# A change to a kernel

A Trainium2 kernel in raw Bass. Each change is traced through the code before it is run; then its result is given, and at the end why.

## The inputs

From the reference program:

~~~python
kernel_name = 'mk_vit_tower_d1_tok_img4096_r4_5c1ca8'
~~~

The reference program's inputs, by name, type and shape:

~~~text
x: float32 [64, 128, 64, 2]
L0_tok_log_dt: float32 [128, 2]
L0_tok_Lambda: float32 [64, 2]
L0_attn_Wq: float32 [1024, 1024]
L0_attn_Wk: float32 [1024, 256]
L0_attn_Wv: float32 [1024, 256]
L0_attn_Wo: float32 [1024, 1024]
L0_ffn_A: float32 [8, 16, 1024]
L0_ffn_B: float32 [8, 1024, 16]
L0_ffn_Wr: float32 [8, 1024]
L0_ffn_br: float32 [8]
~~~

## The kernel

This version passes the check below. Parts that the changes do not touch are left out, as marked.

~~~python
from contextlib import ExitStack
import concourse.bass as bass
import numpy as np
from concourse import mybir
f32 = mybir.dt.float32
f16 = mybir.dt.float16
ALU = mybir.AluOpType
ACT = mybir.ActivationFunctionType
AX = mybir.AxisListType
P = 128
NB = 64
T = 128
D = 1024
NS = 64
H, G, HD = 32, 8, 32
HG = H // G
KC = D // P
NF, R = 8, 16
AW = NF * R + NF
WS = 64.0
INV_WS = 1.0 / WS
LN_EPS = 1e-5
RECIP_EPS = 1e-7
HALF = D // 2
RP = 4
FFN_SCALE = 2.0 * NF
ROPE_BASE = 500000.0
TOPS = 4
QROW = D // TOPS
DIG = 16
SEG = 16
NPOS = DIG + SEG
TOP_ORDER = (0, 2, 1, 3)
LENGTHS = 2 + TOPS
TC = 16
CHUNKS = T // TC
WIN = 4
WINDOWS = T // WIN
PER_CHUNK = TC // WIN
XT = 8
ZR = 4
HR = 3
XR = 3
XWR = 4
LEAD = 3
ON_ACT = 3
MAGIC = 12582912.0
INV_2PI = 0.15915494309189535
TWO_PI_HI = 6.28125
TWO_PI_LO = 2.0 * float(np.pi) - 6.28125
PI_SAFE = 3.1415925
C_IDENT, C_MASK = 0, 128
C_QC, C_QS, C_KC, C_KS = 256, 288, 320, 352
C_POS = 384
C_END = C_POS + NPOS
C_LEN = C_END + 2
C_DEL = C_LEN + LENGTHS
C_RE = C_DEL + LENGTHS
C_IM, C_NRE, C_SIGN = C_RE + 1, C_RE + 2, C_RE + 3
C_N = C_RE + 4
# ... lines 61 to 82 left out
def vit_layer(nc, x, log_dt, lam, wq, wk, wv, wo, aw, bm, br, consts, h0, out):
    with ExitStack() as keep:
        def sbk(name, shape, dt=f32):
            return keep.enter_context(nc.sbuf_tensor(name, shape, dt))
        W = {
            "cst": sbk("cst", [P, C_N]),
            "br_all": sbk("br_all", [P, NF]),
            "wq_hi": sbk("wq_hi", [P, KC, D], f16), "wq_lo": sbk("wq_lo", [P, KC, D], f16),
            "wo_hi": sbk("wo_hi", [P, KC, D], f16), "wo_lo": sbk("wo_lo", [P, KC, D], f16),
            "wkv_hi": sbk("wkv_hi", [P, KC, 512], f16), "wkv_lo": sbk("wkv_lo", [P, KC, 512], f16),
            "aw_hi": sbk("aw_hi", [P, KC, AW], f16), "aw_lo": sbk("aw_lo", [P, KC, AW], f16),
            "bm_hi": sbk("bm_hi", [P, D], f16), "bm_lo": sbk("bm_lo", [P, D], f16),
        }
        s4_stage(nc, x, log_dt, lam, wq, wk, wv, wo, aw, bm, br, consts, h0, W)
        layer_stage(nc, h0, out, W)
V_F, V_X, V_E, V_T, N_PRE = 15, 16, 17, 26, 49
def s4_stage(nc, x, log_dt, lam, wq, wk, wv, wo, aw, bm, br, consts, h0, W):
    with ExitStack() as ctx:
        def sb(name, shape, dt=f32):
            return ctx.enter_context(nc.sbuf_tensor(name, shape, dt))
        def sem(name):
            return ctx.enter_context(nc.semaphore(name))
        def ps(name):
            return ctx.enter_context(nc.psum_tensor(name, [P, 512], f32))
        cst = W["cst"]
        re_row, im_row, neg_re_row, row_sign = (cst[:, c:c + 1] for c in (C_RE, C_IM, C_NRE, C_SIGN))
        z = [sb(f"z{i}", [P, 4, QROW]) for i in range(ZR)]
        xa = [sb(f"xa{i}", [P, XT, NB]) for i in range(XR)]
        xb = [sb(f"xb{i}", [P, XT, NB]) for i in range(XR)]
        xw = [sb(f"xw{i}", [P, WIN, TOPS, NB]) for i in range(XWR)]
        pi = sb("pi", [P, WIN, TOPS, NB])
        expo = sb("expo", [P, T, NPOS])
        theta = sb("theta", [P, TC, NPOS])
        turns = sb("turns", [P, TC, NPOS])
        tab = [sb(f"tab{i}", [P, TC, 2, NPOS]) for i in range(2)]
        hout = [sb(f"hout{i}", [P, 2, HALF]) for i in range(HR)]
        wst = [sb(f"wst{i}", [P, KC * AW]) for i in range(2)]
        top_r = sb("top_r", [P, TOPS, T])
        lam_p = sb("lam_p", [P, 2])
        gt0 = sb("gt0", [P, 1])
        sgn = sb("sgn", [P, 1])
        off = sb("off", [P, 2])
# ... lines 125 to 135 left out
        def part(buf, at, n):
            return buf[:, at:at + n]
        def rows(buf, at, n):
            return buf[:, at:at + n * T].rearrange("p (a t) -> p a t", a=n)
        ldt, dt, tau, dden = part(b0, 0, 2 * T), part(b0, 2 * T, 2 * T), rows(b0, 4 * T, 2), rows(b0, 6 * T, 2)
# ... lines 141 to 166 left out
        pi_done = sem("pi_done")
        xw_done = sem("xw_done")
        z_made = sem("z_made")
        z_sum = sem("z_sum")
        tok_done = sem("tok_done")
        h_copied = sem("h_copied")
        h_sent = [sem(f"h_sent{i}") for i in range(HR)]
        TV, TA, TP = 10, 3, 3
        SUM_AT = (1, 3)
        def summed(g):
            return g // (TC // 2) == CHUNKS - 1 or g % 2 == 1 and g // 2 % PER_CHUNK in SUM_AT
        def sums_before(g):
            return sum(summed(n) for n in range(g))
        PIECES = []
        for k in range(CHUNKS):
            PIECES += [(4 * k + 1, "wq", k, D, 1), (4 * k + 2, "wo", k, D, 1), (4 * k + 3, "wkv", k, 512, 2)]
            if k < 2:
                PIECES.append((4 * k + 4, ("aw", "bm")[k], None, (KC * AW, D)[k], 1))
        SRC = {"wq": (wq,), "wo": (wo,), "wkv": (wk, wv), "aw": (aw,), "bm": (bm,)}
        def loads_until(n):
            return 16 * sum(PIECES[i][4] for i in range(n % 2, n + 1, 2))
        def weight(name, k):
# ... lines 189 to 191 left out
            return t[:, :, :].rearrange("p k n -> p (k n)") if name.startswith("aw") else t[:, :]
        def across(row, k, *shape):
            a = row[:, k * TC:k * TC + TC].unsqueeze(2)
            return a.broadcast_to([P, TC, shape[0]]) if len(shape) == 1 else \
                a.unsqueeze(3).broadcast_to([P, TC, *shape])
        def first_angles(eng, k):
            return eng.tensor_tensor(theta[:, :, :], across(zi, k, NPOS),
                                     pos[:, :].unsqueeze(1).broadcast_to([P, TC, NPOS]), ALU.mult)
        def table_i(eng, k):
            return eng.tensor_tensor(tab[k % 2][:, :, 1, :], expo[:, k * TC:k * TC + TC, :], theta[:, :, :], ALU.mult)
# ... lines 202 to 204 left out
        with nc.Block() as block:
            @block.sync
            def _(sp):
                def load_x(q):
                    slot, toks = q % XR, slice(XT * q, XT * q + XT)
                    if q >= XR:
                        sp.wait_ge(pr_done, 2 * (q - XR) + 2)
                        sp.wait_ge(pi_done, 2 * (q - XR) + 2)
                    sp.dma_start(xa[slot][:, :, :],
                                 x[:, :, toks, :].rearrange("r n t c -> (r n) t c")).then_inc(x_in[slot], 16)
                    for r in range(2):
                        sp.dma_start(xb[slot][r * NS:r * NS + NS, :, :], x[1 - r, :, toks, :]).then_inc(x_in[slot], 16)
                def load_weight(n):
                    _, name, k, width, _ = PIECES[n]
                    if n >= 2:
                        sp.wait_ge(w_lo, n - 1)
                    at = 0
                    for src in SRC[name]:
                        piece = src if k is None else src[k * P:k * P + P, :]
                        sp.dma_start(wst[n % 2][:, at:at + piece.shape[1]], piece).then_inc(w_in[n % 2], 16)
                        at += piece.shape[1]
                def store(g):
                    sp.wait_ge(h_copied, 2 * g + 2)
                    for j in range(2):
                        sp.dma_start(h0[:, 2 * g:2 * g + 2, HALF * j:HALF * j + HALF],
                                     hout[g % HR][NB * j:NB * j + NB, :, :]).then_inc(h_sent[g % HR], 16)
                sp.dma_start(ldt, log_dt.rearrange("t r -> (t r)").partition_broadcast(P)).then_inc(small_in, 16)
                for r in range(2):
                    sp.dma_start(lam_p[r * NS:(r + 1) * NS, :], lam).then_inc(small_in, 16)
                sp.dma_start(cst[:, :], consts).then_inc(small_in, 16)
                sp.dma_start(W["br_all"][:, :], br.partition_broadcast(P)).then_inc(small_in, 16)
                load_x(0)
                load_x(1)
                load_weight(0)
                load_weight(1)
                load_x(2)
                sent = 2
                for w in range(WINDOWS):
                    if w % 2 == 1 and w // 2 + 3 < T // XT:
                        load_x(w // 2 + 3)
                    store(2 * w)
                    while sent < len(PIECES) and PIECES[sent - 2][0] <= w:
                        load_weight(sent)
                        sent += 1
                    store(2 * w + 1)
                for i in range(HR):
                    sp.wait_ge(h_sent[i], 32 * len(range(i, T // 2, HR)))
            @block.gpsimd
            def _(pool):
                def add(w):
                    pool.wait_ge(pr_done, w + 1)
                    pool.wait_ge(pi_done, w + 1)
                    xw_w = xw[w % XWR]
                    nc.gpsimd.tensor_tensor(xw_w[:, :, :, :], xw_w[:, :, :, :], pi[:, :, :, :],
                                            ALU.add).then_inc(xw_done, 1)
                pool.wait_ge(pre_v, N_PRE)
                for w in range(WINDOWS):
                    k, at = (w - 1) // PER_CHUNK, (w - 1) % PER_CHUNK
                    if w >= 1 and k + 1 < CHUNKS:
                        lows = sum(piece[0] < w - 1 for piece in PIECES)
                        if at in (0, 2, 3) and lows:
                            pool.wait_ge(w_lo, lows)
                        if at == 0:
                            pool.wait_ge(tab_v, TV * k + 10)
                            first_angles(nc.gpsimd, k + 1).then_inc(tab_p, 1)
                        if at == 2:
                            pool.wait_ge(tab_a, TA * (k + 1) + 2)
                            pool.wait_ge(z_made, k * (TC // 2))
                            table_i(nc.gpsimd, k + 1).then_inc(tab_p, 1)
                        if at == 3:
                            pool.wait_ge(tab_v, TV * (k + 1) + 7)
                            pool.wait_ge(tab_p, TP * (k + 1) + 2)
                            digits_m1(nc.gpsimd, k + 1).then_inc(tab_p, 1)
                    add(w)
            @block.scalar
            def _(act):
                A = nc.scalar
                def sines(k):
                    act.wait_ge(tab_v, TV * k + 5)
                    A.activation(half[:, :, :], theta[:, :, :], ACT.Sin, scale=0.5).then_inc(tab_a, 1)
                    act.wait_ge(tab_a, TA * k + 1)
                    A.activation(theta[:, :, :], theta[:, :, :], ACT.Sin).then_inc(tab_a, 1)
                    A.activation(half[:, :, :], half[:, :, :], ACT.Square).then_inc(tab_a, 1)
                def products(w, e):
                    q, slot = w // 2, w // 2 % XR
                    if e == 0:
                        act.wait_ge(x_in[slot], 48 * (q // XR + 1))
                        if w >= XWR:
                            act.wait_ge(tok_done, WIN * (w - XWR) + WIN)
                    t = WIN * w + e
                    for c in range(TOPS):
                        last = A.activation(xw[w % XWR][:, e, c, :], xa[slot][:, t % XT, :], ACT.Copy,
                                            scale=top_r[:, c, t:t + 1])
                    if e == ON_ACT - 1:
                        last.then_inc(pr_done, 1)
                def evict(t):
                    g = t // 2
                    act.wait_ge(tok_done, t + 1)
                    if t % 2 == 0 and g >= HR:
                        act.wait_ge(h_sent[g % HR], 32 * (g // HR))
                    A.activation(hout[g % HR][:, t % 2, :], hps[t % 4][:, :], ACT.Copy).then_inc(h_copied, 1)
                def weight_hi(n):
                    _, name, k, width, _ = PIECES[n]
                    act.wait_ge(w_in[n % 2], loads_until(n))
                    A.activation(weight(name + "_hi", k), wst[n % 2][:, 0:width], ACT.Copy, scale=WS).then_inc(w_hi, 1)
                act.wait_ge(small_in, 80)
                A.activation(dt, ldt, ACT.Exp).then_inc(pre_a, 1)
                act.wait_ge(pre_v, V_F)
                A.activation(sy, pf, ACT.Sin).then_inc(pre_a, 1)
                A.activation(hy, pf, ACT.Sin, scale=0.5).then_inc(pre_a, 1)
                sines(0)
                act.wait_ge(pre_v, V_X)
                A.activation(tau, xr[:, 0:2, :], ACT.Tanh, scale=0.5).then_inc(pre_a, 1)
                A.activation(mag, xr[:, 2:LENGTHS, :], ACT.Exp).then_inc(pre_a, 1)
                act.wait_ge(pre_v, V_E)
                for toks in (slice(0, TC), slice(TC, T)):
                    A.activation(expo[:, toks, :], expo[:, toks, :], ACT.Exp).then_inc(pre_a, 1)
                act.wait_ge(pre_v, V_T)
                for w in range(LEAD):
                    for e in range(ON_ACT):
                        products(w, e)
                for w in range(WINDOWS):
                    k = w // PER_CHUNK
                    if w % PER_CHUNK == 1 and k + 1 < CHUNKS:
                        sines(k + 1)
                    for e in range(WIN):
                        if e < ON_ACT and w + LEAD < WINDOWS:
                            products(w + LEAD, e)
                        evict(WIN * w + e)
                    for n, piece in enumerate(PIECES):
                        if piece[0] == w + 1:
                            weight_hi(n)
            @block.vector
            def _(dve):
                V = nc.vector
                steps = [0]
                def step(*instructions):
                    for ins in instructions:
                        ins.then_inc(pre_v, 1)
                    steps[0] += len(instructions)
                    dve.wait_ge(pre_v, steps[0])
                def angles(k):
# ... lines 347 to 350 left out
                    dve.wait_ge(tab_v, TV * k + 1)
                    V.tensor_scalar(turns[:, :, :], turns[:, :, :], MAGIC, None, ALU.subtract).then_inc(tab_v, 1)
                    dve.wait_ge(tab_v, TV * k + 2)
                    V.scalar_tensor_tensor(theta[:, :, :], turns[:, :, :], -TWO_PI_HI, theta[:, :, :],
# ... lines 355 to 361 left out
                def tables(k):
                    dve.wait_ge(tab_a, TA * k + 3)
                    dve.wait_ge(pre_a, 7 if k else 6)
                    V.tensor_scalar(half[:, :, :], half[:, :, :], -2.0, 1.0, ALU.mult, ALU.add).then_inc(tab_v, 1)
                    if k == 0:
# ... lines 367 to 430 left out
                step(V.tensor_scalar(zr[:, :], dt_v[:, :, 0], lam_p[:, 0:1], None, ALU.mult),
                     V.tensor_scalar(zi[:, :], dt_v[:, :, 1], lam_p[:, 1:2], None, ALU.mult))
                def lengthened(row):
                    return (row[:, :].unsqueeze(1).broadcast_to([P, LENGTHS, T]),
                            length[:, :].unsqueeze(2).broadcast_to([P, LENGTHS, T]))
# ... lines 436 to 509 left out
            def _(pe):
                for w in range(WINDOWS):
                    pe.wait_ge(xw_done, w + 1)
                    for g in (2 * w, 2 * w + 1):
                        pe.wait_ge(z_made, g + 1)
                        if summed(g):
                            pe.wait_ge(z_sum, sums_before(g) + 1)
                        parts = 1 if summed(g) else 2
                        for t in (2 * g, 2 * g + 1):
                            if t >= 4:
                                pe.wait_ge(h_copied, t - 3)
                            for i in range(2):
                                for m in range(parts):
                                    last = pe.matmul(hps[t % 4][:, QROW * i:QROW * i + QROW],
                                                     xw[w % XWR][:, t % WIN, 2 * i:2 * i + 2, :],
                                                     z[g % ZR][:, 2 * (t % 2) + m, :],
                                                     start=(m == 0), stop=(m == parts - 1))
                            last.then_inc(tok_done, 1)
def layer_stage(nc, h0, out, W):
    with ExitStack() as ctx:
        def sb(name, shape, dt=f32):
            return ctx.enter_context(nc.sbuf_tensor(name, shape, dt))
        def sem(name):
            return ctx.enter_context(nc.semaphore(name))
        def ps(name):
            return ctx.enter_context(nc.psum_tensor(name, [P, 512], f32))
        cst = W["cst"]
        ident = cst[:, C_IDENT:C_IDENT + P]
        mask = cst[:, C_MASK:C_MASK + P]
        h_ln = sb("h_ln", [P, D])
        h_res = sb("h_res", [P, D])
        xn = sb("xn", [P, D])
        xs = [sb(f"xs{i}", [P, 2, D], f16) for i in range(2)]
        xt = [sb(f"xt{i}", [P, 2 * KC, P], f16) for i in range(2)]
        x2t = sb("x2t", [P, 2 * KC, P], f16)
        bn = [sb(f"bn{i}", [P, 12]) for i in range(2)]
        mv = [sb(f"mv{i}", [P, 2]) for i in range(2)]
        nrm = [sb(f"nrm{i}", [P, 8]) for i in range(2)]
        rt_c = sb("rt_c", [P, 512])
        rt_s = sb("rt_s", [P, 512])
# ... lines 550 to 561 left out
        pr = [sb(f"pr{i}", [P, HG * P]) for i in range(2)]
        rsum = [sb(f"rsum{i}", [P, HG]) for i in range(2)]
        rinv = [sb(f"rinv{i}", [P, HG]) for i in range(2)]
        p16 = [sb(f"p16{i}", [P, 2 * HG * P], f16) for i in range(2)]
        pt = [sb(f"pt{i}", [P, 2 * HG, P], f16) for i in range(RP)]
        ctx_t = [sb(f"ctx_t{i}", [P, 2 * G, P], f16) for i in range(2)]
        h1 = [sb(f"h1{i}", [P, D]) for i in range(2)]
        z8 = sb("z8", [P, NF])
        e8 = sb("e8", [P, NF])
        w8 = sb("w8", [P, NF])
        s8 = sb("s8", [P, 4])
        ls = sb("ls", [P, P])
        ls_hi = sb("ls_hi", [P, P], f16)
        ls_lo = sb("ls_lo", [P, P], f16)
        h2 = sb("h2", [P, D])
        s_ps = [ps(f"s_ps{i}") for i in range(2)]
        pv_ps, pa, pb, pc, pd, tx = (ps(n) for n in ("pv_ps", "pa", "pb", "pc", "pd", "tx"))
        ln_in = sem("ln_in")
        res_in = sem("res_in")
        out_sent = sem("out_sent")
        xth_in = sem("xth_in")
        xtl_in = sem("xtl_in")
        x2t_in = sem("x2t_in")
        qt_in = [sem(f"qt_in{i}") for i in range(2)]
# ... lines 586 to 599 left out
        ln_x = [sem(f"ln_x{i}") for i in range(2)]
        xh_done = [sem(f"xh_done{i}") for i in range(2)]
        xl_done = [sem(f"xl_done{i}") for i in range(2)]
# ... lines 603 to 611 left out
        ln_v = [sem(f"ln_v{i}") for i in range(2)]
        kv_used = sem("kv_used")
        q_used = sem("q_used")
# ... lines 615 to 626 left out
        def has(b):
            return not isinstance(b, int) or 0 <= b < NB
        def reached(eng, s, per, b, k=0):
            if isinstance(b, int):
                if b < 0 or per * b + k == 0:
                    return
                if b >= NB:
                    b, k = NB, 0
            eng.wait_ge(s, per * b + k)
        def landed(eng, b, g):
            reached(eng, pt_in[g % RP], 16 * (G // RP), b, 16 * (g // RP + 1))
        def group(i, s):
            return (i - 1, s + G) if s < 0 else (i + 1, s - G) if s >= G else (i, s)
        def bodies(eng, body):
            for i in range(-3, NB + 3):
                body(i, i % 2)
        with nc.Block() as block:
            @block.sync
            def _(sp):
                def row(ap, b):
                    return ap[bass.ds(b, 1), :, :].rearrange("b t d -> (b t) d")
                def load_ln(b):
                    if not has(b):
                        return
                    reached(sp, xl_done[0], 2, b)
                    sp.dma_start(h_ln[:, :], row(h0, b)).then_inc(ln_in, 16)
                def load_res(b):
                    if not has(b):
                        return
                    reached(sp, h1_done, 2, b)
                    sp.dma_start(h_res[:, :], row(h0, b)).then_inc(res_in, 16)
                def store(b):
                    if not has(b):
                        return
                    reached(sp, h2_done, 2, b, 2)
                    sp.dma_start(row(out, b), h2[:, :]).then_inc(out_sent, 16)
                def x_high_transpose(b, odd):
                    if not has(b):
# ... lines 665 to 667 left out
                    reached(sp, kv_done, 1, b - 2, 1)
                    sp.dma_start_transpose(xt[odd][:, 0:KC, :], xs[0][:, 0, :]).then_inc(xth_in, 16)
                def x_low_transpose(b, odd):
                    if not has(b):
# ... lines 672 to 674 left out
                    reached(sp, kv_done, 1, b - 2, 1)
                    sp.dma_start_transpose(xt[odd][:, KC:, :], xs[0][:, 1, :]).then_inc(xtl_in, 16)
                def x2_transpose(b):
                    if not has(b):
# ... lines 679 to 681 left out
                    sp.dma_start_transpose(x2t[:, :, :],
                                           xs[1][:, :, :].rearrange("p a d -> p (a d)")).then_inc(x2t_in, 16)
                def q_transpose(b, half):
                    if not has(b):
# ... lines 686 to 692 left out
                def k_transpose(b, half):
                    if not has(b):
                        return
                    reached(sp, kd_done, 1, b, 1)
                    reached(sp, s_done, G, b - 1, G // 2 * (half + 1))
                    groups = slice(G // 2 * half, G // 2 * (half + 1))
                    sp.dma_start_transpose(kt[:, groups, :],
                                           ks[:, groups, :, :, :].rearrange("p g a b d -> p (g a b d)")
                                           ).then_inc(kt_in[half], 16)
                def p_transpose(b, g):
                    if not has(b):
                        return
                    reached(sp, pl_done, G, b, g + 1)
                    pb_, pg = group(b, g - RP)
                    reached(sp, pv_done, G // 4, pb_, pg // 4 + 1)
                    sp.dma_start_transpose(pt[g % RP][:, :, :], p16[g % 2][:, :]).then_inc(pt_in[g % RP], 16)
                def body(i, odd):
# ... lines 710 to 721 left out
                    x_low_transpose(i + 2, odd)
                    q_transpose(i + 1, 0)
                    p_transpose(i, 4)
                    p_transpose(i, 5)
                    k_transpose(i + 1, 0)
                    store(i - 3)
                bodies(sp, body)
                sp.wait_ge(out_sent, 16 * NB)
            @block.tensor
            def _(pe):
                def products(bank, x, name, cols, k0, k1):
                    w_hi, w_lo = W[name + "_hi"], W[name + "_lo"]
                    for k in range(k0, k1):
                        pe.matmul(bank, x[:, k, :], w_hi[:, k, cols], start=(k == 0), stop=False)
                        pe.matmul(bank, x[:, k, :], w_lo[:, k, cols], start=False, stop=False)
                        last = pe.matmul(bank, x[:, KC + k, :], w_hi[:, k, cols], start=False, stop=(k == KC - 1))
                    return last
                def x_products(b, bank, x, name, cols, j0, j1):
                    w_hi, w_lo = W[name + "_hi"], W[name + "_lo"]
                    for n in range(3 * j0, 3 * j1):
                        if n == 0:
                            reached(pe, xth_in, 16, b, 16)
                        if n == 2 * KC:
                            reached(pe, xtl_in, 16, b, 16)
                        k, w = (n // 2, (w_hi, w_lo)[n % 2]) if n < 2 * KC else (n - 2 * KC, w_hi)
                        last = pe.matmul(bank, x[:, k if n < 2 * KC else KC + k, :], w[:, k, cols],
                                         start=(n == 0), stop=(n == 3 * KC - 1))
                    return last
# ... lines 750 to 774 left out
                    last.then_inc(pv_done, 1)
                def kv(b, odd, k0, k1):
                    if not has(b):
                        return
                    if k0 == 0:
                        reached(pe, h1_done, 2, b - 3, 1)
                    last = x_products(b, pa[:, :], xt[odd], "wkv", slice(0, 512), k0, k1)
                    if k1 == KC:
                        last.then_inc(kv_done, 1)
                def q_half(b, odd, half, k0, k1):
                    if not has(b):
                        return
                    if k0 == 0 and half == 0:
                        reached(pe, h1_done, 2, b - 3, 2)
                    if k0 == 0 and half == 1:
                        reached(pe, q_used, 2, b - 1, 2)
                    last = x_products(b, (pb, pc)[half][:, :], xt[odd], "wq",
                                      slice(512 * half, 512 * half + 512), k0, k1)
                    if k1 == KC:
                        last.then_inc(q_done, 1)
                def wo_half(b, odd, half, k0, k1):
                    if not has(b):
                        return
                    if k0 == 0 and half == 0:
                        reached(pe, kv_used, 1, b + 2, 1)
                    if k0 == 0 and half == 1:
# ... lines 801 to 807 left out
                def low(b):
# ... lines 809 to 811 left out
                    reached(pe, x2t_in, 16, b, 16)
                    products(pd[:, 0:AW], x2t, "aw", slice(0, AW), 0, KC).then_inc(low_done, 1)
                def ls_transpose(b):
                    if not has(b):
# ... lines 816 to 819 left out
                def out_half(b, half):
# ... lines 821 to 825 left out
                    pe.matmul(bank[:, :], ls_hi[:, :], W["bm_lo"][:, cols], start=False, stop=False)
                    pe.matmul(bank[:, :], ls_lo[:, :], W["bm_hi"][:, cols], start=False, stop=True).then_inc(out_done, 1)
                def body(i, odd):
                    kv(i + 1, 1 - odd, 5, 7)
# ... lines 830 to 873 left out
            def _(act):
                A = nc.scalar
# ... lines 876 to 884 left out
                def p_high(b, g):
# ... lines 886 to 889 left out
                    landed(act, pb_, pg)
                    A.activation(p16[g % 2][:, 0:HG * P], pr[g % 2][:, :], ACT.Copy).then_inc(ph_done, 1)
                def ctx_high(b, m, odd):
                    if not has(b):
# ... lines 894 to 897 left out
                    A.activation(ctx_t[odd][:, 4 * m:4 * m + 4, :], pv_ps[:, :].rearrange("p (g q) -> p g q", g=4),
                                 ACT.Copy).then_inc(ctxh_done, 1)
                def norm_root(w, b):
                    if not has(b):
                        return
                    reached(act, ln_v[w], 8, b, 4)
                    A.activation(nrm[w][:, 1:2], nrm[w][:, 0:1], ACT.Ln).then_inc(ln_y[w], 1)
                    reached(act, ln_y[w], 2, b, 1)
                    A.activation(nrm[w][:, 2:3], nrm[w][:, 1:2], ACT.Exp, scale=-0.5).then_inc(ln_y[w], 1)
                def norm_apply(w, b, odd):
                    if not has(b):
                        return
                    reached(act, ln_v[w], 8, b, 8)
                    if w:
                        reached(act, xl_done[1], 2, b)
                    dst, src = (xn, h1[odd]) if w else (h_ln, h_ln)
                    A.activation(dst[:, :], src[:, :], ACT.Identity, bias=nrm[w][:, 6:7],
                                 scale=nrm[w][:, 5:6]).then_inc(ln_x[w], 1)
                def x_high(w, b):
                    if not has(b):
                        return
                    reached(act, ln_x[w], 1, b, 1)
                    reached(act, (xth_in, x2t_in)[w], 16, b)
                    A.activation(xs[w][:, 0, :], (h_ln, xn)[w][:, :], ACT.Copy).then_inc(xh_done[w], 1)
                def q_high_a(b):
                    if not has(b):
                        return
                    reached(act, q_sum, 2, b, 1)
                    reached(act, qt_in[0], 16, b)
                    A.activation(qs[:, 0:16, 0, 0, :], qr[:, :].rearrange("p (h d) -> p h d", d=HD),
                                 ACT.Copy).then_inc(qh_done, 1)
                def q_high_b(b):
                    if not has(b):
# ... lines 931 to 933 left out
                    A.activation(qs[:, 16:32, 0, 0, :], qr[:, :].rearrange("p (h d) -> p h d", d=HD),
                                 ACT.Copy).then_inc(qh_done, 1)
                def k_high(b):
                    if not has(b):
# ... lines 938 to 941 left out
                    A.activation(ks[:, :, 0, 0, :], kr[:, :].rearrange("p (h d) -> p h d", d=HD),
                                 ACT.Copy).then_inc(kh_done, 1)
                def v_high(b, odd):
                    if not has(b):
                        return
                    reached(act, kv_used, 1, b, 1)
                    reached(act, pv_done, G // 4, b - 1)
                    A.activation(v_hi[odd][:, :], vf[:, :], ACT.Copy).then_inc(vh_done, 1)
                def router_exp(b):
                    if not has(b):
# ... lines 952 to 955 left out
                def ls_high(b):
# ... lines 957 to 959 left out
                    reached(act, out_done, 2, b)
                    A.activation(ls_hi[:, :], tx[:, 0:P], ACT.Copy).then_inc(lsh_done, 1)
                def body(i, odd):
                    norm_apply(0, i + 2, None)
# ... lines 964 to 995 left out
            def _(dve):
                V = nc.vector
                def mask_min(b, g):
                    if not has(b):
                        return
                    reached(dve, s_done, G, b, g + 1)
                    pb_, pg = group(b, g - 2)
                    reached(dve, pl_done, G, pb_, pg + 1)
                    for j in range(HG):
                        cols = slice(j * P, (j + 1) * P)
                        V.tensor_tensor_reduce(pr[g % 2][:, cols], s_ps[g % 2][:, cols],
                                               mask, 1.0, 3e38, ALU.add, ALU.min,
                                               smin[g % 2][:, j:j + 1]).then_inc(masked, 1)
                def reciprocals(b, g):
                    if not has(b):
                        return
                    reached(dve, exp_done, G, b, g + 1)
                    V.reciprocal(rinv[g % 2][:, :], rsum[g % 2][:, :]).then_inc(rinv_done, 1)
                def ctx_low(b, m, odd):
                    if not has(b):
                        return
                    reached(dve, ctxh_done, G // 4, b, m + 1)
                    V.tensor_tensor(ctx_t[odd][:, G + 4 * m:G + 4 * m + 4, :],
                                    pv_ps[:, :].rearrange("p (g q) -> p g q", g=4),
                                    ctx_t[odd][:, 4 * m:4 * m + 4, :], ALU.subtract).then_inc(ctxl_done, 1)
                def norm_half(w, src, b, half):
                    V.bn_stats(bn[w][:, 6 * half:6 * half + 6], src[:, 512 * half:512 * half + 512]).then_inc(ln_v[w], 1)
                def norm_stats(w, b):
                    reached(dve, ln_v[w], 8, b, 2)
                    V.bn_aggr(mv[w][:, :], bn[w][:, :]).then_inc(ln_v[w], 1)
                    reached(dve, ln_v[w], 8, b, 3)
                    V.tensor_scalar(nrm[w][:, 0:1], mv[w][:, 1:2], LN_EPS, None, ALU.add).then_inc(ln_v[w], 1)
                def norm_refine(w, b):
                    if not has(b):
                        return
                    v, y, a, c, scale, shift = (nrm[w][:, n:n + 1] for n in (0, 2, 3, 4, 5, 6))
                    reached(dve, ln_y[w], 2, b, 2)
                    V.scalar_tensor_tensor(a, y, v, y, ALU.mult, ALU.mult).then_inc(ln_v[w], 1)
                    reached(dve, ln_v[w], 8, b, 5)
                    V.tensor_scalar(c, a, -0.5, 1.5, ALU.mult, ALU.add).then_inc(ln_v[w], 1)
                    reached(dve, ln_v[w], 8, b, 6)
                    V.tensor_tensor(scale, y, c, ALU.mult).then_inc(ln_v[w], 1)
                    reached(dve, ln_v[w], 8, b, 7)
                    V.scalar_tensor_tensor(shift, mv[w][:, 0:1], -1.0, scale, ALU.mult, ALU.mult).then_inc(ln_v[w], 1)
                def norm1_stats(b):
                    if not has(b):
                        return
                    dve.wait_ge(ln_in, 16 * b + 16)
                    norm_half(0, h_ln, b, 0)
                    norm_half(0, h_ln, b, 1)
                    norm_stats(0, b)
                def x_low(w, b, half):
                    if not has(b):
                        return
                    reached(dve, xh_done[w], 1, b, 1)
                    if w == 0:
                        reached(dve, xtl_in, 16, b)
                    cols = slice(HALF * half, HALF * half + HALF)
                    V.tensor_tensor(xs[w][:, 1, cols], (h_ln, xn)[w][:, cols], xs[w][:, 0, cols],
                                    ALU.subtract).then_inc(xl_done[w], 1)
                def rotate(cos_part, sin_part, src, n, at_c, at_s):
                    x4 = src.rearrange("p (h a d) -> p h a d", h=n, a=2)
                    c = cst[:, at_c:at_c + HD].unsqueeze(1).broadcast_to([P, n, HD])
                    V.tensor_tensor(cos_part.rearrange("p (h d) -> p h d", d=HD),
                                    src.rearrange("p (h d) -> p h d", d=HD), c, ALU.mult)
                    y4 = sin_part.rearrange("p (h a d) -> p h a d", h=n, a=2)
                    for a in range(2):
                        sn = cst[:, at_s + a * HD // 2:at_s + (a + 1) * HD // 2]
                        last = V.tensor_tensor(y4[:, :, a, :], x4[:, :, 1 - a, :],
                                               sn.unsqueeze(1).broadcast_to([P, n, HD // 2]), ALU.mult)
                    return last
                def kv_rotate(b):
                    if not has(b):
                        return
                    reached(dve, kv_done, 1, b, 1)
                    reached(dve, vl_done, 1, b)
                    reached(dve, k_sum, 1, b)
                    V.tensor_scalar(vf[:, :], pa[:, G * HD:], INV_WS, None, ALU.mult)
                    rotate(kt_c[:, :], kt_s[:, :], pa[:, 0:G * HD], G, C_KC, C_KS).then_inc(kv_used, 1)
                def q_rotate(b, half):
                    if not has(b):
                        return
                    reached(dve, q_done, 2, b, half + 1)
                    reached(dve, q_sum, 2, b, half)
                    rotate(rt_c[:, :], rt_s[:, :], (pb, pc)[half][:, :], H // 2, C_QC, C_QS).then_inc(q_used, 1)
                def q_double(b, half):
                    if not has(b):
                        return
                    reached(dve, qh_done, 2, b, half + 1)
                    reached(dve, ql_done, 2, b, half + 1)
                    part = qs[:, 16 * half:16 * half + 16, :, :, :].rearrange("p h a b d -> p h a (b d)")
                    V.tensor_copy(part[:, :, 1, :], part[:, :, 0, :]).then_inc(qd_done, 1)
# ... lines 1088 to 1124 left out
                def router_weights(b):
                    if not has(b):
                        return
                    reached(dve, low_e, 1, b, 1)
                    V.reciprocal(s8[:, 2:3], s8[:, 1:2]).then_inc(low_v, 1)
                    reached(dve, low_v, 5, b, 3)
                    V.tensor_scalar(w8[:, :], e8[:, :], s8[:, 2:3], FFN_SCALE * INV_WS, ALU.mult, ALU.mult).then_inc(low_v, 1)
                    reached(dve, low_v, 5, b, 4)
                    V.tensor_tensor(ls[:, :].rearrange("p (h r) -> p h r", r=R),
                                    pd[:, 0:P].rearrange("p (h r) -> p h r", r=R),
                                    w8[:, :].unsqueeze(2).broadcast_to([P, NF, R]), ALU.mult).then_inc(low_v, 1)
                def ls_low(b):
                    if not has(b):
                        return
                    reached(dve, lsh_done, 1, b, 1)
                    V.tensor_tensor(ls_lo[:, :], tx[:, 0:P], ls_hi[:, :], ALU.subtract).then_inc(lsl_done, 1)
                def body(i, odd):
                    x_low(1, i - 2, 1)
                    mask_min(i, 3)
                    reciprocals(i, 2)
                    x_low(0, i + 2, 1)
                    reciprocals(i, 3)
                    ctx_low(i - 1, 1, 1 - odd)
                    ls_low(i - 3)
                    mask_min(i, 4)
                    mask_min(i, 5)
                    reciprocals(i, 4)
# ... lines 1152 to 1162 left out
                    reciprocals(i, 6)
                    router_max(i - 2)
                    reciprocals(i, 7)
                    norm_refine(1, i - 1)
                    router_weights(i - 2)
                    norm_refine(0, i + 3)
                    mask_min(i + 1, 0)
                    mask_min(i + 1, 1)
                    q_double(i + 1, 1)
                    reciprocals(i + 1, 0)
                    x_low(1, i - 1, 0)
                    ctx_low(i, 0, odd)
                    reciprocals(i + 1, 1)
                    kv_rotate(i + 2)
                    q_rotate(i + 2, 0)
                    mask_min(i + 1, 2)
                    x_low(0, i + 3, 0)
                bodies(dve, body)
            @block.gpsimd
            def _(pool):
                def normalise(b, g):
                    if not has(b):
                        return
# ... lines 1186 to 1254 left out
_INS = ['x', 'log_dt', 'lam', 'wq', 'wk', 'wv', 'wo', 'aw', 'bm', 'br', 'consts']
def laid_out(i):
    a, b = i['L0_ffn_A'], i['L0_ffn_B']
    down = np.concatenate([a.reshape(NF * R, D), i['L0_ffn_Wr']], 0)
    return {
        'x': i['x'].transpose(3, 2, 1, 0),
        'log_dt': i['L0_tok_log_dt'], 'lam': i['L0_tok_Lambda'],
        'wq': i['L0_attn_Wq'], 'wk': i['L0_attn_Wk'], 'wv': i['L0_attn_Wv'], 'wo': i['L0_attn_Wo'],
        'aw': down.reshape(AW, KC, P).transpose(2, 1, 0).reshape(P, KC * AW),
        'bm': b.transpose(0, 2, 1).reshape(NF * R, D),
        'br': i['L0_ffn_br'], 'consts': constants(),
    }
def kernel(**inputs):
    import concourse.bacc as bacc
    from concourse.bass_utils import run_bass_kernel_spmd
    nc = bacc.Bacc("TRN2", target_bir_lowering=False, num_devices=1)
    laid = laid_out({name: np.asarray(a) for name, a in inputs.items()})
    arrays, args = {}, []
    for name in _INS:
        arrays[name] = np.ascontiguousarray(laid[name])
        args.append(nc.dram_tensor(name, arrays[name].shape, f32, kind="ExternalInput").ap())
    h0 = nc.dram_tensor("h0", (NB, T, D), f32).ap()
    out = nc.dram_tensor("out", (NB, T, D), f32, kind="ExternalOutput").ap()
    vit_layer(nc, *args, h0, out)
    r = run_bass_kernel_spmd(nc, [arrays], core_ids=[0])
    return r.results[0]["out"]
~~~

## The check

Each version is built for the chip and then run in the instruction-level simulator with its race detector on. The run must end, and the outputs must be finite and agree with the reference within bounds. A version can fail by a data race, a semaphore race, a deadlock, NaN or inf, wrong values, a read of memory that it has not written, or a refusal by the build. The simulator fills memory that was never written with NaN and refuses most reads of bytes that still belong to an earlier tile.

## Change 1, to the kernel above

~~~diff
--- before.py
+++ after.py
@@ -93,10 +93,16 @@
             "aw_hi": sbk("aw_hi", [P, KC, AW], f16), "aw_lo": sbk("aw_lo", [P, KC, AW], f16),
             "bm_hi": sbk("bm_hi", [P, D], f16), "bm_lo": sbk("bm_lo", [P, D], f16),
         }
-        s4_stage(nc, x, log_dt, lam, wq, wk, wv, wo, aw, bm, br, consts, h0, W)
-        layer_stage(nc, h0, out, W)
+        for i in range(HR):
+            W[f"rows{i}"] = sbk(f"rows{i}", [P, 2, HALF])
+        for i in range(2):
+            W[f"h_ln{i}"] = sbk(f"h_ln{i}", [P, D])
+        h_sent = [keep.enter_context(nc.semaphore(f"h_sent{i}")) for i in range(HR)]
+        ln_in = [keep.enter_context(nc.semaphore(f"ln_in{i}")) for i in range(2)]
+        s4_stage(nc, x, log_dt, lam, wq, wk, wv, wo, aw, bm, br, consts, h0, W, h_sent, ln_in)
+        layer_stage(nc, h0, out, W, h_sent, ln_in)
 V_F, V_X, V_E, V_T, N_PRE = 15, 16, 17, 26, 49
-def s4_stage(nc, x, log_dt, lam, wq, wk, wv, wo, aw, bm, br, consts, h0, W):
+def s4_stage(nc, x, log_dt, lam, wq, wk, wv, wo, aw, bm, br, consts, h0, W, h_sent, ln_in):
     with ExitStack() as ctx:
         def sb(name, shape, dt=f32):
             return ctx.enter_context(nc.sbuf_tensor(name, shape, dt))
@@ -115,7 +121,7 @@
         theta = sb("theta", [P, TC, NPOS])
         turns = sb("turns", [P, TC, NPOS])
         tab = [sb(f"tab{i}", [P, TC, 2, NPOS]) for i in range(2)]
-        hout = [sb(f"hout{i}", [P, 2, HALF]) for i in range(HR)]
+        hout = [W[f"rows{i}"] for i in range(HR)]
         wst = [sb(f"wst{i}", [P, KC * AW]) for i in range(2)]
         top_r = sb("top_r", [P, TOPS, T])
         lam_p = sb("lam_p", [P, 2])
@@ -170,7 +176,6 @@
         z_sum = sem("z_sum")
         tok_done = sem("tok_done")
         h_copied = sem("h_copied")
-        h_sent = [sem(f"h_sent{i}") for i in range(HR)]
         TV, TA, TP = 10, 3, 3
         SUM_AT = (1, 3)
         def summed(g):
@@ -223,6 +228,14 @@
                         piece = src if k is None else src[k * P:k * P + P, :]
                         sp.dma_start(wst[n % 2][:, at:at + piece.shape[1]], piece).then_inc(w_in[n % 2], 16)
                         at += piece.shape[1]
+                def sent(g):
+                    for i in range(HR):
+                        sp.wait_ge(h_sent[i], 32 * len(range(i, g + 1, HR)))
+                def first_rows(g):
+                    sp.wait_ge(h_copied, 2 * g + 2)
+                    for j in range(2):
+                        sp.dma_start(W["h_ln0"][2 * g:2 * g + 2, HALF * j:HALF * j + HALF],
+                                     hout[g % HR][NB * j:NB * j + 1, :, :]).then_inc(ln_in[0], 16)
                 def store(g):
                     sp.wait_ge(h_copied, 2 * g + 2)
                     for j in range(2):
@@ -238,17 +251,23 @@
                 load_weight(0)
                 load_weight(1)
                 load_x(2)
-                sent = 2
+                loaded = 2
                 for w in range(WINDOWS):
                     if w % 2 == 1 and w // 2 + 3 < T // XT:
                         load_x(w // 2 + 3)
                     store(2 * w)
-                    while sent < len(PIECES) and PIECES[sent - 2][0] <= w:
-                        load_weight(sent)
-                        sent += 1
-                    store(2 * w + 1)
-                for i in range(HR):
-                    sp.wait_ge(h_sent[i], 32 * len(range(i, T // 2, HR)))
+                    while loaded < len(PIECES) and PIECES[loaded - 2][0] <= w:
+                        load_weight(loaded)
+                        loaded += 1
+                    if w < WINDOWS - 1:
+                        store(2 * w + 1)
+                    if w == WINDOWS - 2:
+                        first_rows(T // 2 - 3)
+                        sent(T // 2 - 4)
+                        sp.dma_start(W["h_ln0"][0:T - 6, :],
+                                     h0[0:1, 0:T - 6, :].rearrange("b t d -> (b t) d")).then_inc(ln_in[0], 16)
+                first_rows(T // 2 - 2)
+                store(T // 2 - 1)
             @block.gpsimd
             def _(pool):
                 def add(w):
@@ -334,6 +353,10 @@
                     for n, piece in enumerate(PIECES):
                         if piece[0] == w + 1:
                             weight_hi(n)
+                act.wait_ge(h_copied, T)
+                for j in range(2):
+                    act.dma_start(W["h_ln0"][T - 2:T, HALF * j:HALF * j + HALF],
+                                  hout[(T // 2 - 1) % HR][NB * j:NB * j + 1, :, :]).then_inc(ln_in[0], 16)
             @block.vector
             def _(dve):
                 V = nc.vector
@@ -525,7 +548,7 @@
                                                      z[g % ZR][:, 2 * (t % 2) + m, :],
                                                      start=(m == 0), stop=(m == parts - 1))
                             last.then_inc(tok_done, 1)
-def layer_stage(nc, h0, out, W):
+def layer_stage(nc, h0, out, W, h_sent, ln_in):
     with ExitStack() as ctx:
         def sb(name, shape, dt=f32):
             return ctx.enter_context(nc.sbuf_tensor(name, shape, dt))
@@ -536,7 +559,7 @@
         cst = W["cst"]
         ident = cst[:, C_IDENT:C_IDENT + P]
         mask = cst[:, C_MASK:C_MASK + P]
-        h_ln = sb("h_ln", [P, D])
+        h_ln = [W[f"h_ln{i}"] for i in range(2)]
         h_res = sb("h_res", [P, D])
         xn = sb("xn", [P, D])
         xs = [sb(f"xs{i}", [P, 2, D], f16) for i in range(2)]
@@ -565,7 +588,7 @@
         p16 = [sb(f"p16{i}", [P, 2 * HG * P], f16) for i in range(2)]
         pt = [sb(f"pt{i}", [P, 2 * HG, P], f16) for i in range(RP)]
         ctx_t = [sb(f"ctx_t{i}", [P, 2 * G, P], f16) for i in range(2)]
-        h1 = [sb(f"h1{i}", [P, D]) for i in range(2)]
+        h1 = [W[f"rows{i}"][:, :, :].rearrange("p t l -> p (t l)") for i in range(2)]
         z8 = sb("z8", [P, NF])
         e8 = sb("e8", [P, NF])
         w8 = sb("w8", [P, NF])
@@ -573,10 +596,9 @@
         ls = sb("ls", [P, P])
         ls_hi = sb("ls_hi", [P, P], f16)
         ls_lo = sb("ls_lo", [P, P], f16)
-        h2 = sb("h2", [P, D])
+        h2 = W["rows2"][:, :, :].rearrange("p t l -> p (t l)")
         s_ps = [ps(f"s_ps{i}") for i in range(2)]
         pv_ps, pa, pb, pc, pd, tx = (ps(n) for n in ("pv_ps", "pa", "pb", "pc", "pd", "tx"))
-        ln_in = sem("ln_in")
         res_in = sem("res_in")
         out_sent = sem("out_sent")
         xth_in = sem("xth_in")
@@ -646,10 +668,10 @@
                 def row(ap, b):
                     return ap[bass.ds(b, 1), :, :].rearrange("b t d -> (b t) d")
                 def load_ln(b):
-                    if not has(b):
-                        return
-                    reached(sp, xl_done[0], 2, b)
-                    sp.dma_start(h_ln[:, :], row(h0, b)).then_inc(ln_in, 16)
+                    if not has(b) or b == 0:
+                        return
+                    reached(sp, xl_done[0], 2, b - 1)
+                    sp.dma_start(h_ln[b % 2][:, :], row(h0, b)).then_inc(ln_in[b % 2], 16)
                 def load_res(b):
                     if not has(b):
                         return
@@ -725,6 +747,8 @@
                     p_transpose(i, 5)
                     k_transpose(i + 1, 0)
                     store(i - 3)
+                for i in range(HR):
+                    sp.wait_ge(h_sent[i], 32 * len(range(i, T // 2, HR)))
                 bodies(sp, body)
                 sp.wait_ge(out_sent, 16 * NB)
             @block.tensor
@@ -778,6 +802,8 @@
                         return
                     if k0 == 0:
                         reached(pe, h1_done, 2, b - 3, 1)
+                        if b < 3:
+                            reached(pe, kv_used, 1, b - 1, 1)
                     last = x_products(b, pa[:, :], xt[odd], "wkv", slice(0, 512), k0, k1)
                     if k1 == KC:
                         last.then_inc(kv_done, 1)
@@ -786,6 +812,8 @@
                         return
                     if k0 == 0 and half == 0:
                         reached(pe, h1_done, 2, b - 3, 2)
+                        if b < 3:
+                            reached(pe, q_used, 2, b - 1, 1)
                     if k0 == 0 and half == 1:
                         reached(pe, q_used, 2, b - 1, 2)
                     last = x_products(b, (pb, pc)[half][:, :], xt[odd], "wq",
@@ -905,20 +933,25 @@
                     reached(act, ln_y[w], 2, b, 1)
                     A.activation(nrm[w][:, 2:3], nrm[w][:, 1:2], ACT.Exp, scale=-0.5).then_inc(ln_y[w], 1)
                 def norm_apply(w, b, odd):
-                    if not has(b):
+                    if not has(b) or w == 0 and b == 0:
                         return
                     reached(act, ln_v[w], 8, b, 8)
                     if w:
                         reached(act, xl_done[1], 2, b)
-                    dst, src = (xn, h1[odd]) if w else (h_ln, h_ln)
+                    dst, src = (xn, h1[odd]) if w else (h_ln[b % 2], h_ln[b % 2])
                     A.activation(dst[:, :], src[:, :], ACT.Identity, bias=nrm[w][:, 6:7],
                                  scale=nrm[w][:, 5:6]).then_inc(ln_x[w], 1)
                 def x_high(w, b):
                     if not has(b):
                         return
+                    if w == 0 and b == 0:
+                        reached(act, ln_v[0], 8, 0, 8)
+                        A.activation(xs[0][:, 0, :], h_ln[0][:, :], ACT.Identity, bias=nrm[0][:, 6:7],
+                                     scale=nrm[0][:, 5:6]).then_inc(xh_done[0], 1)
+                        return
                     reached(act, ln_x[w], 1, b, 1)
                     reached(act, (xth_in, x2t_in)[w], 16, b)
-                    A.activation(xs[w][:, 0, :], (h_ln, xn)[w][:, :], ACT.Copy).then_inc(xh_done[w], 1)
+                    A.activation(xs[w][:, 0, :], (h_ln[b % 2], xn)[w][:, :], ACT.Copy).then_inc(xh_done[w], 1)
                 def q_high_a(b):
                     if not has(b):
                         return
@@ -1030,20 +1063,25 @@
                         return
                     v, y, a, c, scale, shift = (nrm[w][:, n:n + 1] for n in (0, 2, 3, 4, 5, 6))
                     reached(dve, ln_y[w], 2, b, 2)
-                    V.scalar_tensor_tensor(a, y, v, y, ALU.mult, ALU.mult).then_inc(ln_v[w], 1)
+                    V.tensor_scalar(a, y, v, y, ALU.mult, ALU.mult).then_inc(ln_v[w], 1)
                     reached(dve, ln_v[w], 8, b, 5)
                     V.tensor_scalar(c, a, -0.5, 1.5, ALU.mult, ALU.add).then_inc(ln_v[w], 1)
                     reached(dve, ln_v[w], 8, b, 6)
-                    V.tensor_tensor(scale, y, c, ALU.mult).then_inc(ln_v[w], 1)
+                    V.tensor_scalar(scale, y, c, None, ALU.mult).then_inc(ln_v[w], 1)
                     reached(dve, ln_v[w], 8, b, 7)
-                    V.scalar_tensor_tensor(shift, mv[w][:, 0:1], -1.0, scale, ALU.mult, ALU.mult).then_inc(ln_v[w], 1)
+                    V.tensor_scalar(shift, mv[w][:, 0:1], scale, -1.0, ALU.mult, ALU.mult).then_inc(ln_v[w], 1)
                 def norm1_stats(b):
                     if not has(b):
                         return
-                    dve.wait_ge(ln_in, 16 * b + 16)
-                    norm_half(0, h_ln, b, 0)
-                    norm_half(0, h_ln, b, 1)
+                    dve.wait_ge(ln_in[b % 2], 16 * (b // 2) + (16 if b % 2 else 112))
+                    norm_half(0, h_ln[b % 2], b, 0)
+                    norm_half(0, h_ln[b % 2], b, 1)
                     norm_stats(0, b)
+                def first_apply():
+                    reached(dve, ln_v[0], 8, 0, 8)
+                    V.tensor_scalar(xn[:, :], h_ln[0][:, :], nrm[0][:, 5:6], nrm[0][:, 6:7],
+                                    ALU.mult, ALU.add).then_inc(ln_x[0], 1)
+                    reached(dve, ln_x[0], 1, 0, 1)
                 def x_low(w, b, half):
                     if not has(b):
                         return
@@ -1051,7 +1089,7 @@
                     if w == 0:
                         reached(dve, xtl_in, 16, b)
                     cols = slice(HALF * half, HALF * half + HALF)
-                    V.tensor_tensor(xs[w][:, 1, cols], (h_ln, xn)[w][:, cols], xs[w][:, 0, cols],
+                    V.tensor_tensor(xs[w][:, 1, cols], (h_ln[b % 2], xn)[w or b == 0][:, cols], xs[w][:, 0, cols],
                                     ALU.subtract).then_inc(xl_done[w], 1)
                 def rotate(cos_part, sin_part, src, n, at_c, at_s):
                     x4 = src.rearrange("p (h a d) -> p h a d", h=n, a=2)
@@ -1142,7 +1180,8 @@
                     x_low(1, i - 2, 1)
                     mask_min(i, 3)
                     reciprocals(i, 2)
-                    x_low(0, i + 2, 1)
+                    if i >= 0:
+                        x_low(0, i + 2, 1)
                     reciprocals(i, 3)
                     ctx_low(i - 1, 1, 1 - odd)
                     ls_low(i - 3)
@@ -1166,6 +1205,8 @@
                     norm_refine(1, i - 1)
                     router_weights(i - 2)
                     norm_refine(0, i + 3)
+                    if i == -3:
+                        first_apply()
                     mask_min(i + 1, 0)
                     mask_min(i + 1, 1)
                     q_double(i + 1, 1)
@@ -1173,10 +1214,14 @@
                     x_low(1, i - 1, 0)
                     ctx_low(i, 0, odd)
                     reciprocals(i + 1, 1)
+                    if i < -1:
+                        x_low(0, i + 3, 0)
+                        x_low(0, i + 3, 1)
                     kv_rotate(i + 2)
                     q_rotate(i + 2, 0)
                     mask_min(i + 1, 2)
-                    x_low(0, i + 3, 0)
+                    if i >= -1:
+                        x_low(0, i + 3, 0)
                 bodies(dve, body)
             @block.gpsimd
             def _(pool):
@@ -1267,7 +1312,7 @@
 def kernel(**inputs):
     import concourse.bacc as bacc
     from concourse.bass_utils import run_bass_kernel_spmd
-    nc = bacc.Bacc("TRN2", target_bir_lowering=False, num_devices=1)
+    nc = bacc.Bacc("TRN2", target_bir_lowering=False, num_devices=1, dynamic_dma_scratch_size=1024)
     laid = laid_out({name: np.asarray(a) for name, a in inputs.items()})
     arrays, args = {}, []
     for name in _INS:
~~~

### Trace

1. Hunks in order.
 - `vit_layer`: `rows0..2`, `h_ln0..1`, `h_sent` and `ln_in` are now held over both stages.
 - s4: `hout` aliases `rows`, and the local `h_sent` goes.
 - SP in s4: new `sent` and `first_rows`, the counter renamed `loaded`, a bulk load into `h_ln0`, a later `store(63)`, and the final `h_sent` waits removed.
 - ACT in s4: two DMAs into `h_ln0[126:128]`.
 - Layer: `h_ln` doubled, `h1` and `h2` alias `rows`, `load_ln` skips b=0, and `h_sent` waits stand before the bodies.
 - PE: extra `kv_used` and `q_used` waits for b<3.
 - ACT: b=0 skips `norm_apply` and has its own `x_high`.
 - DVE: `tensor_scalar` forms, `first_apply`, and moved `x_low(0, ...)`.
 - Builder: `dynamic_dma_scratch_size=1024`.

2. Does every row of `h_ln0` get written? WINDOWS=32 and T//2=64. At w=30 SP issues `store(60)`, `store(61)`, then `first_rows(61)` (rows 122,123), then `sent(60)`, then the bulk load of rows 0..121 (groups 0..60). At w=31 it issues `store(62)`; then come `first_rows(62)` (rows 124,125) and `store(63)`. ACT fills rows 126,127. Each partition pair 0 and 64 of `hout` supplies the two column halves of sequence 0. All 128 rows are covered once.

3. Is the bulk load behind its stores? `sent(60)` waits for 32*21=672 on slot 0, and 32*20=640 on slots 1 and 2. Slot 1 also has store 61 in flight, so could its partial increments replace those of store 58? `store(61)` first waits for `h_copied` 124, and the evict of token 122 waits for `h_sent[1]` at 32*(61//3)=640. Store 58 had therefore fully landed before store 61 was issued. Slot 2 has no store 62 yet, and slot 0 ends at 60. The Trainium skill's DMA page warns of exactly such shared semaphores; the evict wait closes this one.

4. `ln_in[0]` for b=0: 32 (group 61) + 16 (bulk) + 32 (group 62) + 32 (ACT) = 112. `norm1_stats(0)` waits for 112. For b=2 the value is 16+112=128; for b=1 it is 16, and for b=3 it is 32. Could `load_ln(2)` add to the first 112? It waits `xl_done[0]` >= 2, reached only after x_low of b=0, which follows the 112. Load 3 waits for 4, after b=1. Neither can fill an earlier wait.

5. Is a `hout` slot overwritten under the new readers? Group 63 uses slot 0 behind store 60 (672). Slots 1 and 2 are not rewritten in s4. ACT's DMA waits `h_copied` 128, its own 128 evicts, so it reads finished data. `sent` as a function no longer collides with the counter, because the counter is now `loaded`.

6. The removed s4 waits let DMAs run past the Block. Their memory and semaphores live in `keep`, so the layer cannot allocate over them. SP waits for h_sent totals 22*32, 21*32 and 21*32 before any body, hence before `load_ln(1)`, `load_res(0)` and every transpose. Writes of `h1` or `h2` follow PE products, which wait for `xth_in` from SP. The reads counted on `ln_in[0]` are complete at 112, before that chain starts. The residual code is left out, but that chain stands in printed `x_products`.

7. Space: s4 grows by the two `h_ln` tensors, 8192 bytes per partition. The layer swaps h1 and h2 (12288) for rows (12288) and gains one `h_ln`, 4096 bytes. The scratch reduction gives back 15 KiB if the default is the 16 KiB the Trainium skill's SBUF page names. All printed DMAs issue from SP or ACT, and the ring carveout serves the GpSimd path. Growth fits.

8. b=0 normalisation. `first_apply` waits for ln_v[0]=8, writes `xn`, and increments ln_x[0] to 1. `x_high(0,0)` waits for 8, writes xs[0] high from `h_ln[0]` with the same scale and bias, and increments xh_done[0]. `x_low` selects index `w or b == 0`: True gives `xn` for b=0, False gives `h_ln` for later b, and w=1 gives `xn`. The difference is formed against an fp32 value written under that name. DVE waits for ln_x[0] >= 1 before reading it.
 Could ACT satisfy that 1 with b=1? `norm_apply(0,1)` waits for ln_v[0]=16, whose last increment comes from `norm_refine(0,1)` in DVE body -2, later on that queue. ACT's `x_high(0,1)` waits for 2, needing both.

9. `xn` reuse: `norm_apply(1,0)` writes it once ln_v[1] is 8, which DVE raises in body 1. The b=0 x_low reads are in body -3, and later DVE work waits on data derived from them. `nrm[0]` columns 5 and 6 are rewritten by `norm_refine(0,1)`, after x_low(0,0) waited for xh_done[0] >= 1, so ACT's read is over.

10. `h_ln` reuse: load b waits xl_done[0] >= 2*(b-1), meaning block b-2 is finished. x_low itself waited on x_high, so ACT's reads are done too. Last trip b=63: waits for 124, blocks 0..61.

11. x_low schedule. Body -3 does both halves of b=0, body -2 both halves of b=1, body -1 half 0 of b=2, body 0 half 1 of b=2 and half 0 of b=3. Body 61 ends with no block 64. Each half occurs once, in order, so the xl_done counts hold.

12. Does the move create a cycle? In body -2 DVE now needs xh_done[0]=2 and xtl_in=16 before `kv_rotate(0)`. xtl_in comes from the b=0 low transpose, ready after body -3. `x_high(0,1)` needs `norm_apply(0,1)`, the first line of ACT body -1, and ln_v=16, given earlier in DVE body -2. A cycle would follow if ACT waited on `kv_used` 1 (`v_high(0)`) before `x_high(0,1)`. ACT's body order is left out, so this remains open and no printed line shows the cycle.

13. New PE waits. kv(1) waits kv_used >= 1, kv(2) waits for 2, and b=0 returns since b-1 is negative. q half 0 waits q_used 1 for b=1 and 3 for b=2. They guard pa and pb while no h1_done wait exists. `kv_rotate(0)` needs only kv(0), and DVE reaches `kv_rotate(1)` after `mask_min(0,1)`, which needs early scores. PE's body is left out apart from its first call, `kv(i + 1, 1 - odd, 5, 7)`. That call puts the start of kv(2) no later than body 1, so nothing printed places it ahead of the scores of block 0.

14. Changed DVE operands: y*v*y, y*c and mean*scale*-1 keep their values. Pointer scalars are [P,1] fp32, and the Trainium skill allows two of one dtype. Each dependent step keeps its ln_v wait. The aliased h1 and h2 are contiguous 1024-element views, so slicing matches the former shape.

15. The DMA shapes [1,2,512] to [2,512] hold equal elements. The source stays in one partition and the destination steps partitions in dim 0. The Trainium skill does not say whether the builder wants equal ranks, which leaves a small refusal risk.

16. Weighing: no certain fault was found. The open risks are the DVE/ACT start-up order in step 12 and the rank difference in step 15. The riskiest new access is the bulk read of `h0` with store 61 in flight, closed by the evict wait `act.wait_ge(h_sent[g % HR], 32 * (g // HR))`. The forecast is a pass.

Verdict before the run: it passes the check (chance of passing: 77 in 100).

### Result

The version passed the check. It also gave the right result on a Trainium2 chip.

## Why change 1 passed

A near version was refused by the build:

~~~text
AssertionError: Cannot rearrange SBTensorHandle or PSumTensorHandle across different partitions
  line 102, in vit_layer: s4_stage(nc, x, log_dt, lam, wq, wk, wv, wo, aw, bm, br, consts, h0, W, h_sent, ln_in)
  line 211, in s4_stage: @block.sync
  line 263, in _: first_rows(T // 2 - 3)
  line 236, in first_rows: sp.dma_start(W["h_ln0"][2 * g:2 * g + 2, :].rearrange("t (j l) -> j t l", j=2),
~~~

From that version to this one (the hunks that bear on the fault; 5 others are left out):

~~~diff
--- before.py
+++ after.py
@@ -234,6 +234,7 @@
                 def first_rows(g):
                     sp.wait_ge(h_copied, 2 * g + 2)
-                    sp.dma_start(W["h_ln0"][2 * g:2 * g + 2, :].rearrange("t (j l) -> j t l", j=2),
-                                 hout[g % HR][0:NB + 1:NB, :, :]).then_inc(ln_in[0], 16)
+                    for j in range(2):
+                        sp.dma_start(W["h_ln0"][2 * g:2 * g + 2, HALF * j:HALF * j + HALF],
+                                     hout[g % HR][NB * j:NB * j + 1, :, :]).then_inc(ln_in[0], 16)
                 def store(g):
                     sp.wait_ge(h_copied, 2 * g + 2)
~~~

The easiest place to break was `first_rows`, which lays one `hout` row from each of partitions 0 and 64 into two column halves of `h_ln0`. The near version did this in one DMA, with the SBUF destination viewed through `.rearrange("t (j l) -> j t l", j=2)`. Here `t` is the partition dimension and `j` is cut from the columns, so the view puts a column part in front of the partitions. The build refused exactly that line: "Cannot rearrange SBTensorHandle or PSumTensorHandle across different partitions". The rule comes from the message. The Trainium skill's SBUF page agrees for compute operands, and its DMA page for SBUF-side patterns, that partitions come from dim 0.

The passing version loops `for j in range(2)` and writes `W["h_ln0"][2 * g:2 * g + 2, HALF * j:HALF * j + HALF]`. Partitions stay in dim 0 and the half is a plain slice. The source is `hout[g % HR][NB * j:NB * j + 1, :, :]`, one partition.

Splitting also doubles the increments. Three groups now give 3 × 32 = 96, plus 16 for the bulk load, so 112. The near version's `first_rows` raised `ln_in[0]` by only 16 per group; its wait is not printed. In the passing version `(16 if b % 2 else 112)` matches the count of 112.

The trace in hindsight. The deciding steps are 2, 4 and 15: row coverage, the recounted 112, and a destination that "steps partitions in dim 0". Step 15 left the rank difference between [1,2,512] and [2,512] open; the build's acceptance settles it. Step 15 did not set out the rule on rearranging across partitions, which the near version met. Step 12 rested on ACT's left-out body order, and step 13 partly on PE's; the passing run shows no deadlock there, though the printed lines alone do not prove it. Step 6 relied in part on left-out residual code, and step 7's 15 KiB on an assumed default.

To carry over. When a DMA is changed to gather from several partitions into column parts of an SBUF tile, check that no `rearrange` on the SBUF side moves the partition dimension off dim 0. If the DMA is split instead, recount the semaphore wait that collects it.
